# A change to a kernel

A Trainium2 kernel in raw Bass. Each change is traced through the code before it is run; then its result is given, and at the end why.

## The inputs

The reference program's inputs, by name, type and shape:

~~~text
L0_attn_hidden_states: float32 [4, 256, 512]
L0_attn_Wq: float32 [4096, 512]
L0_attn_Wk: float32 [1024, 512]
L0_attn_Wv: float32 [1024, 512]
L0_attn_Wo: float32 [512, 4096]
L0_attn_Wg: float32 [4096, 512]
L0_attn_Win: float32 [32, 512]
L0_attn_dt_bias: float32 [32]
L0_attn_A_log_bias: float32 [32]
L0_attn_gnorm_w: float32 [128]
L0_ffn_router_weight: float32 [64, 512]
L0_ffn_router_bias: float32 [64]
L0_ffn_expert_bias: float32 [64, 512]
L1_attn_in_proj_w: float32 [18560, 512]
L1_attn_conv_w: float32 [10240, 1, 4]
L1_attn_conv_b: float32 [10240]
L1_attn_dt_bias: float32 [128]
L1_attn_A_log: float32 [128]
L1_attn_D: float32 [128]
L1_attn_norm_w: float32 [8192]
L1_attn_out_proj_w: float32 [512, 8192]
L1_ffn_A: float32 [64, 16, 512]
L1_ffn_B: float32 [64, 512, 16]
L1_ffn_Wr: float32 [64, 512]
~~~

## The kernel

This version passes the check below. Parts that the changes do not touch are left out, as marked.

~~~python
from contextlib import ExitStack, contextmanager
import numpy as np
import concourse.bass as bass
from concourse import mybir
F32, F32R, BF16 = mybir.dt.float32, mybir.dt.float32r, mybir.dt.bfloat16
ALU = mybir.AluOpType
ACT = mybir.ActivationFunctionType
AX = mybir.AxisListType
ds = bass.ds
P = 128
NB, SEQ, HID = 4, 256, 512
TOK = NB * SEQ
NT = TOK // P
KC = HID // P
SLAB = 512
HALF = TOK // 2
EPS = 1e-5
HEAD = 32
H0, KV0, D0 = 32, 8, 128
REP0 = H0 // KV0
H1, P1, N1, G1 = 128, 64, 128, 8
# ... lines 22 to 24 left out
NE = 64
RANK = 16
NEG = -3.0e38
GATE_OUT = [("g", 0), ("g", 1), ("g", 2), ("g", 3), ("g", 4), ("o", 0), ("g", 5), ("o", 1),
            ("g", 6), ("o", 2), ("g", 7), ("o", 3), ("o", 4), ("o", 5), ("o", 6), ("o", 7)]
TURN = [4, 6, 8, 10, 11, 12, 13, 14]
# ... lines 31 to 33 left out
GRING = 5
def alone(eng):
    eng.nop(nofuse=True)
# ... lines 37 to 40 left out
def bc(ap, shape):
    return ap.unsqueeze(len(shape) - 1).broadcast_to(shape)
@contextmanager
def joined(nc, K):
    with ExitStack() as K.mem:
        K.block = K.mem.enter_context(nc.Block())
        yield
class Core:
    pass
def build(nc, d, out):
    K = Core()
    with ExitStack() as ctx:
        K.sems = []
# ... lines 54 to 57 left out
        def sb(name, shape, dt=F32):
            return ctx.enter_context(nc.sbuf_tensor(name, shape, dt))
        K.X = sb("X", [P, NT, HID])
        K.XTH = sb("XTH", [P, KC, TOK], F32R)
        K.XTL = sb("XTL", [P, KC, TOK], F32R)
        K.SH = [sb(f"slab_hi{i}", [P, KC, SLAB], F32R) for i in range(2)]
        K.SL = [sb(f"slab_lo{i}", [P, KC, SLAB], F32R) for i in range(2)]
        K.RAW = [sb(f"slab_raw{i}", [P, SLAB]) for i in range(KC)]
        K.ident = sb("ident", [P, P])
        K.st6 = sb("stats", [P, NT, 6])
        K.mv = sb("mean_var", [P, NT, 2])
        K.rstd = sb("rstd", [P, NT])
        K.mhalf = sb("minus_half", [P, NT])
        def bank(name):
            return ctx.enter_context(nc.psum_tensor(name, [P, SLAB], F32))
        K.PJ = [bank("proj0"), bank("proj1")]
        K.PT = bank("turned")
        K.PD = bank("decay")
        K.PY = bank("core_y")
        K.PO = bank("core_o")
        K.raw_loaded = [sem(f"raw_loaded{c}") for c in range(KC)]
        K.hi_done, K.lo_done = sem("hi_done"), sem("lo_done")
        K.unit_done = sem("unit_done")
        K.y_ready, K.turned = sem("y_ready"), sem("turned")
        K.ot_hi, K.ot_lo = sem("ot_hi"), sem("ot_lo")
        K.slab = K.unit = K.tile = 0
        S = {n: sem(n) for n in SEMS}
        K.S = S
        setup_phase(nc, K, d)
        rows = [nc.dram_tensor(f"rows_{n}", s, BF16, kind="Internal").ap() for n, s in
                (("g0", (3, NB, H0, SEQ)), ("n0", (NB, 3 * H0, SEQ)), ("r0", (NB, 3 * H0, SEQ)),
                 ("g1", (3, P, TOK)), ("n1", (3 * P, TOK)))]
        bc_scratch = nc.dram_tensor("bc_scratch", (2 * G1 * N1, TOK), F32, kind="Internal").ap()
# ... lines 91 to 96 left out
        with ExitStack() as mem:
            dt1 = mem.enter_context(nc.sbuf_tensor("dt1", [P, NT, P], F32))
            from_start = mem.enter_context(nc.sbuf_tensor("from_start", [P, NB, P], F32))
            to_end = mem.enter_context(nc.sbuf_tensor("to_end", [P, NB, P], F32))
            K.CW = mem.enter_context(nc.sbuf_tensor("conv_w", [P, (INTER + 2 * G1 * N1) // P, 4], F32))
# ... lines 102 to 117 stand in the diff
    + [f"{n}_{v}" for v in "01" for n in ("dt_ld", "dt_a", "dt_v", "dt_T", "dt_c", "dt_st")]
    + [f"{n}_{v}" for v in "01" for n in ("rt_ld", "rt_a", "rt_v", "rt_T", "rt_x")]
# ... lines 120 to 127 left out
def load_chunk(K, sp, n, c, src, width=SLAB):
    sp.wait_ge(K.lo_done, HEAD + KC * n + c - (KC - 1))
    sp.dma_start(K.RAW[c][:, 0:width], src).then_inc(K.raw_loaded[c], 16)
def split_hi(nc, K, act, n, par, c, last_unit, width=SLAB, scale=1.0):
    act.wait_ge(K.raw_loaded[c], HEAD + 16 * (n + 1))
    if c == 0:
        act.wait_ge(K.unit_done, HEAD + last_unit)
    if not isinstance(scale, float):
        alone(act)
    nc.scalar.activation(K.SH[par][:, c, 0:width], K.RAW[c][:, 0:width], ACT.Copy,
                         scale=scale).then_inc(K.hi_done, 1)
def split_lo(nc, K, dve, n, par, c, width=SLAB, scale=None):
    dve.wait_ge(K.hi_done, HEAD + KC * n + c + 1)
    hi = K.SH[par][:, c, 0:width].bitcast(F32)
    if scale is None:
        op = nc.vector.tensor_tensor(K.SL[par][:, c, 0:width], K.RAW[c][:, 0:width], hi, ALU.subtract)
    else:
        op = nc.vector.scalar_tensor_tensor(K.SL[par][:, c, 0:width], K.RAW[c][:, 0:width], scale, hi,
                                            ALU.mult, ALU.subtract)
    op.then_inc(K.lo_done, 1)
def unit(nc, K, pe, par, parts, wait_slab=None, wait_tile=None):
# ... lines 149 to 159 left out
def channel_parts(K, slot, block, half):
    def parts(c):
        a, b = slice(block * P, block * P + P), slice(half * HALF, half * HALF + HALF)
        return K.SH[slot][:, c, a], K.SL[slot][:, c, a], K.XTH[:, c, b], K.XTL[:, c, b]
    return parts
def token_parts(K, slot, t):
    def parts(c):
        a = slice(t * P, t * P + P)
        return K.XTH[:, c, a], K.XTL[:, c, a], K.SH[slot][:, c, :], K.SL[slot][:, c, :]
    return parts
def output_parts(K, slot, t):
    def parts(c):
        return K.OTH[t % 2][:, c, :], K.OTL[t % 2][:, c, :], K.SH[slot][:, c, :], K.SL[slot][:, c, :]
    return parts
# ... lines 174 to 177 left out
        tr = nc.tensor.transpose(K.PT[:, r * P:(r + 1) * P], src[:, r * P:(r + 1) * P], K.ident[:, :])
    tr.then_inc(K.turned, 1)
def tile_hi(nc, K, act, m, t, out_unit):
    act.wait_ge(K.turned, HEAD + m + 1)
    act.wait_ge(K.unit_done, HEAD + out_unit)
    nc.scalar.activation(K.OTH[t % 2][:, :, :].rearrange("p r n -> p (r n)"), K.PT[:, :], ACT.Copy).then_inc(K.ot_hi, 1)
def tile_lo(nc, K, dve, m, t):
    dve.wait_ge(K.ot_hi, HEAD + m + 1)
    return nc.vector.tensor_tensor(K.OTL[t % 2][:, :, :].rearrange("p r n -> p (r n)"), K.PT[:, :],
                                   K.OTH[t % 2][:, :, :].rearrange("p r n -> p (r n)").bitcast(F32),
                                   ALU.subtract).then_inc(K.ot_lo, 1)
def setup_phase(nc, K, d):
    S = K.S
# ... lines 191 to 203 left out
        def _(act):
            for s in rest[1::4]:
                act.sem_inc(s, HEAD)
        @block.tensor
        def _(pe):
            for s in rest[2::4]:
                pe.sem_inc(s, HEAD)
        @block.vector
        def _(dve):
            nc.vector.memset(K.mhalf[:, :], -0.5)
            for s in rest[3::4]:
                dve.sem_inc(s, HEAD)
def first_loads(K, sp, n, src, width):
    for c in range(KC):
        load_chunk(K, sp, n, c, src[:, c, :], width)
def first_hi(nc, K, act, n, last_unit, width):
    for c in range(KC):
        split_hi(nc, K, act, n, n % 2, c, last_unit, width=width)
def first_lo(nc, K, dve, n, width):
    for c in range(KC):
        split_lo(nc, K, dve, n, n % 2, c, width=width)
def stream_stats(nc, K, t, sem):
    nc.vector.bn_stats(K.st6[:, t, :], K.X[:, t, :]).then_inc(sem, 1)
def norm_phase(nc, K, v, src, stats_made):
    S = K.S
    stats, aggr, rs, xn, xnT, xh, xl = (S[f"{n}_{v}"] for n in ("stats", "aggr", "rs", "xn", "xnT", "xh", "xl"))
    N, U = K.slab, K.unit
    mem = K.mem
    ve = mem.enter_context(nc.sbuf_tensor(f"var_eps_{v}", [P, NT], F32))
    XN = [mem.enter_context(nc.sbuf_tensor(f"xn{i}_{v}", [P, HID], F32)) for i in range(4)]
    banks = [K.PJ[0], K.PJ[1], K.PY, K.PO]
    block = K.block
    @block.sync
    def _(sp):
        first_loads(K, sp, N, src, P)
# ... lines 239 to 267 left out
    def _(pool):
        pool.wait_ge(aggr, HEAD + NT)
        alone(pool)
        nc.gpsimd.tensor_scalar(ve[:, :], K.mv[:, :, 1], EPS, None, ALU.add).then_inc(rs, 1)
        pool.wait_ge(rs, HEAD + 1)
        alone(pool)
        nc.gpsimd.tensor_tensor(K.rstd[:, :], ve[:, :], K.mhalf[:, :], ALU.pow).then_inc(rs, 1)
    @block.tensor
    def _(pe):
        if not stats_made:
            pe.wait_ge(S["loaded2"], HEAD + 32)
        for t in range(NT):
            pe.wait_ge(xn, HEAD + t + 1)
            pe.wait_ge(xl, HEAD + t - 3)
            for c in range(KC):
                tr = nc.tensor.transpose(banks[t % 4][:, c * P:(c + 1) * P], XN[t % 4][:, c * P:(c + 1) * P], K.ident[:, :])
            tr.then_inc(xnT, 1)
    @block.scalar
    def _(act):
        first_hi(nc, K, act, N, U, P)
        for t in range(NT):
# ... lines 289 to 294 stand in the diff
    WIDE = TOK if layer else SEQ
    N, U = K.slab, K.unit
    mem = K.mem
    def sb(name, shape, dt=F32):
        return mem.enter_context(nc.sbuf_tensor(f"{name}_{layer}", shape, dt))
# ... lines 300 to 311 left out
    bias, alog, ea = sb("bias", [P, 1]), sb("alog", [P, 1]), sb("ea", [P, 1])
    block = K.block
# ... lines 314 to 336 left out
        for half in range(2):
# ... lines 338 to 402 left out
        def step(op):
            nonlocal n
            n += 1
            op.then_inc(vv, 1)
            dve.wait_ge(vv, HEAD + n)
# ... lines 408 to 439 left out
def attention_phase(nc, K, d, rows, dtk):
    S = K.S
    N, U, T = K.slab, K.unit, K.tile
    SLOTS, OFF = 28, 12
# ... lines 444 to 448 left out
    ended = {1: 0, 2: 4, 3: 12, 4: OFF + 11}
    slab_of = {"k": 0, "v": 0, "q": 1, "g": 2, "o": 3}
    out_slot = {t: OFF + GATE_OUT.index(("o", t)) for t in range(NT)}
    pairs = [(b, p) for b in range(NB) for p in range(3)]
    PAIRS = len(pairs)
    with ExitStack() as mem:
        def sb(name, shape, dt=F32):
            return mem.enter_context(nc.sbuf_tensor(f"at_{name}", shape, dt))
        PS = [K.PO, mem.enter_context(nc.psum_tensor("at_scores", [P, SLAB], F32))]
        PD = [K.PD, mem.enter_context(nc.psum_tensor("at_decay", [P, SLAB], F32))]
# ... lines 459 to 467 left out
        GT = [sb(f"gate{i}", [P, SLAB]) for i in range(GRING)]
# ... lines 469 to 472 left out
        K.OTH = [sb(f"oth{i}", [P, KC, P], F32R) for i in range(2)]
        K.OTL = [sb(f"otl{i}", [P, KC, P], F32R) for i in range(2)]
# ... lines 475 to 478 left out
        block = mem.enter_context(nc.Block())
# ... lines 480 to 709 left out
        def _(pool):
            def round_(g):
                m = T + NT * g
                for s, (kind, i) in enumerate(units):
# ... lines 714 to 746 left out
                    if 1 <= s < 13 and units[s - 1][0] in "kq":
# ... lines 748 to 750 left out
                        nc.gpsimd.tensor_tensor(rotated(s - 1, KL, QL), ropeA[q % 3][:, :],
                                                rotated(s - 1, KH, QH).bitcast(F32), ALU.subtract).then_inc(S["at_rope"], 1)
            with pool.Fori(0, KV0) as g:
                round_(g)
# ... lines 755 to 772 stand in the diff
    banks = [K.PT, K.PO]
    banks4 = [K.PJ[0], K.PJ[1], K.PY, K.PD]
# ... lines 775 to 789 stand in the diff
            pe.wait_ge(av, HEAD + i + 1)
# ... lines 791 to 816 stand in the diff
                                 bias=bias[:, :]).then_inc(av, 1)
        for i in range(2):
            act.wait_ge(tt, HEAD + i + 1)
            nc.scalar.activation(LG[:, 4 * i:4 * i + 4, :], banks[i][:, :].rearrange("p (t e) -> p t e", t=4)[:, :, 0:NE],
# ... lines 821 to 894 stand in the diff
    nc.scalar.activation(acc[:, :], bankp[:, :], ACT.Identity, bias=cb, scale=cw3).then_inc(inc, 1)
# ... lines 896 to 903 left out
def bc_phase(nc, K, d, scratch):
    S = K.S
    N, U = K.slab, K.unit
    mem = K.mem
    acc = [mem.enter_context(nc.sbuf_tensor(f"bc_acc{i}", [P, HALF], F32)) for i in range(4)]
    th = [mem.enter_context(nc.sbuf_tensor(f"bc_th{i}", [P, HALF], F32)) for i in range(2)]
    block = K.block
    first_block = 2 * INTER // 2 // P
    banks = [K.PJ[0], K.PJ[1], K.PY, K.PO]
# ... lines 913 to 929 left out
    def _(pe):
        with pe.Fori(0, 2) as i:
            for j in range(2):
                for u in range(8):
                    pe.wait_ge(S["bc_tap"], HEAD + 3 * (16 * i + 8 * j + u - 3))
                    unit(nc, K, pe, banks[u % 4], channel_parts(K, (N + j) % 2, u % 4, u // 4), wait_slab=N + 2 * i + j)
# ... lines 936 to 971 left out
    def _(pool):
        with pool.Fori(0, 2) as i:
            for u in range(0, 16, 2):
# ... lines 975 to 979 left out
                nc.gpsimd.tensor_tensor(w, w, a, ALU.mult).then_inc(S["bc_p"], 1)
                pool.wait_ge(S["bc_p"], HEAD + 8 * i + u // 2 + 1)
                alone(pool)
# ... lines 983 to 989 stand in the diff
    units = [("x", i) for i in range(8)] + GATE_OUT
# ... lines 991 to 993 left out
    ended = {1: 0, 2: 8, 3: OFF + 11}
    slab_of = {"x": 0, "g": 1, "o": 2}
    out_slot = {t: OFF + GATE_OUT.index(("o", t)) for t in range(NT)}
    HW = HH1 * P1
# ... lines 998 to 1007 stand in the diff
        BT, CT = sb("BT", [P, TOK]), sb("CT", [P, TOK])
        CBM = sb("CBM", [P, NT, P])
        CBO = sb("CBO", [P, NB, P])
        acc = [sb(f"acc{i}", [P, HALF]) for i in range(3)]
# ... lines 1012 to 1018 left out
        GT = [sb(f"gate{i}", [P, SLAB]) for i in range(GRING)]
        K.OTH = [sb(f"oth{i}", [P, KC, P], F32R) for i in range(2)]
        K.OTL = [sb(f"otl{i}", [P, KC, P], F32R) for i in range(2)]
        RHS = [sb(f"g_rows{i}", [P, HH1, SEQ], BF16) for i in range(2)]
        LHS = [sb(f"j_rows{i}", [P, 2, SEQ], BF16) for i in range(2)]
# ... lines 1024 to 1029 stand in the diff
            return ap.rearrange("g p n -> (g p) n")
        @block.sync
        def _(sp):
            def slab(q, j):
# ... lines 1034 to 1046 left out
            def group(g, last):
                for s in range(2):
# ... lines 1049 to 1056 left out
                    row_loads(q, 0)
                    row_loads(q, 1)
# ... lines 1059 to 1065 stand in the diff
            group(G1 - 1, True)
        @block.tensor
        def _(pe):
            def product(q, s, t):
# ... lines 1070 to 1081 left out
                if t % 2:
# ... lines 1083 to 1093 stand in the diff
                    if 4 <= sl < 12:
# ... lines 1095 to 1149 left out
                    if kind == "x":
                        unit(nc, K, pe, XB[i], channel_parts(K, slot, i % 4, i // 4), wait_slab=w)
                    elif kind == "g":
# ... lines 1153 to 1161 stand in the diff
        def _(act):
            act.wait_ge(S["mx_set"], HEAD + 1)
            def half(g, s, last):
                q = 2 * g + s
                n, u0, m = N + 3 * q, U + SLOTS * q, T + NT * q
# ... lines 1167 to 1176 stand in the diff
                        tile_hi(nc, K, act, m + t, t, prev)
# ... lines 1178 to 1192 left out
                    if r in SCORE1:
                        t = SCORE1.index(r)
                        for k in range(2):
                            act.wait_ge(S["mx_d"], HEAD + 16 * q + 2 * t + k + 1)
# ... lines 1197 to 1202 stand in the diff
                        if i == 3:
                            act.wait_ge(K.y_ready, HEAD + m)
# ... lines 1205 to 1229 left out
        def _(dve):
# ... lines 1231 to 1239 left out
            def half(g, s, last):
                q = 2 * g + s
                n, u0, m = N + 3 * q, U + SLOTS * q, T + NT * q
# ... lines 1243 to 1251 stand in the diff
                        i4 = (sl - 4) // 2
                        dve.wait_ge(S["mx_a"], HEAD + 3 * g + i4 + 1)
                        nc.vector.tensor_tensor(CBM[:, 4 * i4:4 * i4 + 4, :], K.PO[:, :].rearrange("p (t n) -> p t n", t=4),
# ... lines 1255 to 1260 left out
                        nc.vector.tensor_tensor(HD[t % 2][:, :], K.PY[:, :], HD[t % 2][:, :], ALU.add).then_inc(S["mx_yb"], 1)
# ... lines 1262 to 1279 left out
                    if 1 + POOL_SILU <= sl < 9:
                        dve.wait_ge(S["mx_th"], HEAD + NT * q + sl)
# ... lines 1282 to 1287 stand in the diff
                                                       ALU.add, ALU.mult).then_inc(S["mx_gate"], 1)
                    elif kind == "o" and s == 1:
                        dve.wait_ge(K.unit_done, HEAD + u0 + sl + 1)
                        dve.wait_ge(S["mx_acc0"], HEAD + NT * g + i + 1)
                        nc.vector.tensor_tensor(ACC[:, i, :], K.PJ[sl % 2][:, :], ACC[:, i, :], ALU.add).then_inc(S["mx_acc1"], 1)
                        dve.wait_ge(S["mx_acc1"], HEAD + NT * g + i + 1)
                        dve.wait_ge(S["mx_rs"], HEAD + 3 * (NT * g + i + 1))
                        nc.vector.scalar_tensor_tensor(K.X[:, i, :], ACC[:, i, :], R1[:, i:i + 1], K.X[:, i, :],
                                                       ALU.mult, ALU.add).then_inc(S["mx_x"], 1)
# ... lines 1297 to 1302 stand in the diff
            for s in range(2):
                half(G1 - 1, s, True)
# ... lines 1305 to 1311 stand in the diff
                for sl in range(SLOTS):
# ... lines 1313 to 1334 left out
                    if s == 1 and r in TURN:
# ... lines 1336 to 1340 left out
                        alone(pool)
                        nc.gpsimd.tensor_scalar(ms[:, t:t + 1], ms[:, t:t + 1], gain, 4 * EPS, ALU.mult, ALU.add).then_inc(S["mx_rs"], 1)
                        pool.wait_ge(S["mx_rs"], HEAD + 3 * (NT * g + t) + 2)
# ... lines 1344 to 1349 stand in the diff
                        hs = HS[:, t, :].rearrange("p (h n) -> p h n", h=HH1)
# ... lines 1351 to 1360 left out
                        pool.wait_ge(K.y_ready, HEAD + m + t - 1)
                        if t == 1:
                            pool.wait_ge(S["mx_hsT"], HEAD + NT * (q + 1))
# ... lines 1364 to 1391 stand in the diff
            for c in range(KC):
                load_chunk(K, sp, N + j, c, d["w_ab"][j, :, c, :])
        for t in range(NT):
            sp.wait_ge(S["ad_gate"], HEAD + NT + t + 1)
            sp.dma_start(out[t * P:(t + 1) * P, :], K.X[:, t, :]).then_inc(S["ad_st"], 16)
        sp.wait_ge(S["ad_st"], HEAD + 16 * NT)
    @block.tensor
# ... lines 1399 to 1448 stand in the diff
def slabs(w):
    n, rows = w.shape[0] // SLAB, SLAB
    return w.reshape(n, rows, KC, P).transpose(0, 3, 2, 1)
# ... lines 1452 to 1486 left out
        "w_r1": np.tile(narrow(a["L1_ffn_Wr"]), (1, 1, P // NE)),
# ... lines 1488 to 1491 left out
    sb = B.transpose(0, 2, 1).reshape(2, KC, P, HID).transpose(0, 2, 1, 3)
# ... lines 1493 to 1503 left out
~~~

## The check

Each version is built for the chip and then run in the instruction-level simulator with its race detector on. The run must end, and the outputs must be finite and agree with the reference within bounds. A version can fail by a data race, a semaphore race, a deadlock, NaN or inf, wrong values, a read of memory that it has not written, or a refusal by the build. The simulator fills memory that was never written with NaN and refuses most reads of bytes that still belong to an earlier tile. The race detector takes semaphore waits and drains, with what follows from them, as order. Queue order serves between TensorE's matmuls and transposes, except in the row-tile case below; on another engine it does not order a compute instruction's write after an earlier compute instruction's read, whatever the distance. It also counts as data races, when nothing orders them, two engines on one PSUM bank and 32-partition quadrant, reads included; two matmuls from different row tiles of one tiling mode into one bank and quadrant; and two Pool instructions in which different Q7 cores both read or both write the same 16 partitions, the cores being counted from each operand's start partition. A wait on an engine's compute instruction covers its earlier compute instructions. Most reads of SBUF or PSUM bytes last written under another tensor's name are refused, padding included.

## Change 1, to the kernel above

~~~diff
--- before.py
+++ after.py
@@ -102,16 +102,11 @@
             K.CB = mem.enter_context(nc.sbuf_tensor("conv_b", [P, (INTER + 2 * G1 * N1) // P], F32))
             with joined(nc, K):
                 norm_phase(nc, K, "b", d["w_r0"], True)
-                router_phase(nc, K, d, 0, None)
+                router_phase(nc, K, d)
                 norm_phase(nc, K, "c", d["w_dt1"], True)
                 decay_phase(nc, K, d, 1, rows[3:5], dt1, from_start, to_end, d["w_bc"][0], SLAB)
                 bc_phase(nc, K, d, bc_scratch)
-            mixer_phase(nc, K, d, rows[3:5], bc_scratch, dt1, from_start, to_end)
-        with joined(nc, K):
-            gates = K.mem.enter_context(nc.sbuf_tensor("adapter_gates", [P, NT, NE], F32))
-            norm_phase(nc, K, "d", d["w_r1"], True)
-            router_phase(nc, K, d, 1, gates)
-            adapter_phase(nc, K, d, gates, out)
+            mixer_phase(nc, K, d, rows[3:5], bc_scratch, dt1, from_start, to_end, out)
 SEMS = (
     ["loaded", "loaded2"]
     + [f"{n}_{v}" for v in "abcd" for n in ("stats", "aggr", "rs", "xn", "xnT", "xh", "xl")]
@@ -289,6 +284,36 @@
             act.wait_ge(xnT, HEAD + t + 1)
             nc.scalar.activation(K.XTH[:, :, t * P:(t + 1) * P],
                                  banks[t % 4][:, :].rearrange("p (c n) -> p c n", c=KC), ACT.Copy).then_inc(xh, 1)
+def tile_aggr(nc, K, dve, v, t):
+    dve.wait_ge(K.S[f"stats_{v}"], HEAD + t + 1)
+    nc.vector.bn_aggr(K.mv[:, t, :], K.st6[:, t, :]).then_inc(K.S[f"aggr_{v}"], 1)
+def tile_rstd(nc, K, pool, v, t, ve):
+    pool.wait_ge(K.S[f"aggr_{v}"], HEAD + t + 1)
+    alone(pool)
+    nc.gpsimd.tensor_scalar(ve[:, t:t + 1], K.mv[:, t, 1:2], EPS, None, ALU.add).then_inc(K.S[f"rs_{v}"], 1)
+    pool.wait_ge(K.S[f"rs_{v}"], HEAD + 2 * t + 1)
+    alone(pool)
+    nc.gpsimd.tensor_tensor(K.rstd[:, t:t + 1], ve[:, t:t + 1], K.mhalf[:, 0:1], ALU.pow).then_inc(K.S[f"rs_{v}"], 1)
+def tile_xn(nc, K, dve, v, t, xn):
+    dve.wait_ge(K.S[f"rs_{v}"], HEAD + 2 * t + 2)
+    dve.wait_ge(K.S[f"xnT_{v}"], HEAD + t - 3)
+    nc.vector.tensor_scalar(xn, K.X[:, t, :], K.mv[:, t, 0:1], K.rstd[:, t:t + 1],
+                            ALU.subtract, ALU.mult).then_inc(K.S[f"xn_{v}"], 1)
+def tile_xt_turn(nc, K, pe, v, t, xn, bank, lo_count):
+    pe.wait_ge(K.S[f"xn_{v}"], HEAD + t + 1)
+    pe.wait_ge(K.S[f"xl_{v}"], HEAD + lo_count)
+    for c in range(KC):
+        tr = nc.tensor.transpose(bank[:, c * P:(c + 1) * P], xn[:, c * P:(c + 1) * P], K.ident[:, :])
+    tr.then_inc(K.S[f"xnT_{v}"], 1)
+def tile_xt_hi(nc, K, act, v, t, bank):
+    act.wait_ge(K.S[f"xnT_{v}"], HEAD + t + 1)
+    nc.scalar.activation(K.XTH[:, :, t * P:(t + 1) * P], bank[:, :].rearrange("p (c n) -> p c n", c=KC),
+                         ACT.Copy).then_inc(K.S[f"xh_{v}"], 1)
+def tile_xt_lo(nc, K, dve, v, t, bank):
+    dve.wait_ge(K.S[f"xh_{v}"], HEAD + t + 1)
+    cols = slice(t * P, (t + 1) * P)
+    nc.vector.tensor_tensor(K.XTL[:, :, cols], bank[:, :].rearrange("p (c n) -> p c n", c=KC),
+                            K.XTH[:, :, cols].bitcast(F32), ALU.subtract).then_inc(K.S[f"xl_{v}"], 1)
 def decay_phase(nc, K, d, layer, rows, dtk, from_start, to_end, first, first_width):
     S = K.S
     ld, av, vv, tt, cc, st = (S[f"{n}_{layer}"] for n in ("dt_ld", "dt_a", "dt_v", "dt_T", "dt_c", "dt_st"))
@@ -755,18 +780,18 @@
     K.slab += 4 * KV0
     K.unit += SLOTS * KV0
     K.tile += NT * KV0
-def router_phase(nc, K, d, layer, gates):
+def router_phase(nc, K, d):
     S = K.S
-    ld, av, vv, tt, xs = (S[f"{n}_{layer}"] for n in ("rt_ld", "rt_a", "rt_v", "rt_T", "rt_x"))
+    ld, av, vv, tt, xs = (S[f"{n}_0"] for n in ("rt_ld", "rt_a", "rt_v", "rt_T", "rt_x"))
     N, U = K.slab, K.unit
     mem = K.mem
     def sb(name, shape, dt=F32):
-        return mem.enter_context(nc.sbuf_tensor(f"rt{layer}_{name}", shape, dt))
+        return mem.enter_context(nc.sbuf_tensor(f"rt0_{name}", shape, dt))
     bias = sb("bias", [P, 1])
     EB = sb("expert_bias", [P, HID])
     scT = sb("scores_T", [P, TOK])
     LG, E, R1, R2 = (sb(n, [P, NT, NE]) for n in ("scores", "exp", "rest", "rest2"))
-    top, top2 = sb("top", [P, NT, 8]), sb("top2", [P, NT, 8])
+    top = sb("top", [P, NT, 8])
     se, rs, ws = sb("sum", [P, NT]), sb("rsum", [P, NT]), sb("wsum", [P, NT])
     wT = sb("wT", [P, SLAB])
     wr, shift, gain = (sb(n, [P, NT]) for n in ("wr", "shift", "gain"))
@@ -775,15 +800,12 @@
     block = K.block
     @block.sync
     def _(sp):
-        if layer:
-            first_loads(K, sp, N + 1, d["w_ab"][0], SLAB)
-        if layer == 0:
-            sp.dma_start(bias[:, :], d["router_bias"]).then_inc(ld, 16)
-            for i in range(2):
-                sp.dma_start(EB[i * NE:(i + 1) * NE, :], d["expert_bias"]).then_inc(ld, 16)
+        sp.dma_start(bias[:, :], d["router_bias"]).then_inc(ld, 16)
+        for i in range(2):
+            sp.dma_start(EB[i * NE:(i + 1) * NE, :], d["expert_bias"]).then_inc(ld, 16)
     @block.tensor
     def _(pe):
-        pe.wait_ge(S["xl_d" if layer else "xl_b"], HEAD + NT)
+        pe.wait_ge(S["xl_b"], HEAD + NT)
         for half in range(2):
             unit(nc, K, pe, half, channel_parts(K, N % 2, 0, half), wait_slab=N)
         for i in range(2):
@@ -791,26 +813,21 @@
             for t in range(4):
                 tr = nc.tensor.transpose(banks[i][:, t * P:(t + 1) * P], scT[:, (4 * i + t) * P:(4 * i + t + 1) * P], K.ident[:, :])
             tr.then_inc(tt, 1)
-        if layer == 0:
-            pe.wait_ge(vv, HEAD + 10)
-            pe.wait_ge(av, HEAD + 4)
-            for t in range(4):
-                tr = nc.tensor.transpose(K.PT[:, t * P:(t + 1) * P], R2[:, 2 * t:2 * t + 2, :].rearrange("p t e -> p (t e)"), K.ident[:, :])
-            tr.then_inc(tt, 1)
-            pe.wait_ge(av, HEAD + 6)
-            pe.wait_ge(ld, HEAD + 48)
-            for t in range(NT):
-                pe.wait_ge(xs, HEAD + t - 3)
-                rows = slice((t % 2) * NE, (t % 2 + 1) * NE)
-                nc.tensor.matmul(banks4[t % 4][:, :], wT[rows, (t // 2) * P:(t // 2 + 1) * P], EB[rows, :],
-                                 start=True, stop=True).then_inc(tt, 1)
+        pe.wait_ge(vv, HEAD + 10)
+        pe.wait_ge(av, HEAD + 4)
+        for t in range(4):
+            tr = nc.tensor.transpose(K.PT[:, t * P:(t + 1) * P], R2[:, 2 * t:2 * t + 2, :].rearrange("p t e -> p (t e)"), K.ident[:, :])
+        tr.then_inc(tt, 1)
+        pe.wait_ge(av, HEAD + 6)
+        pe.wait_ge(ld, HEAD + 48)
+        for t in range(NT):
+            pe.wait_ge(xs, HEAD + t - 3)
+            rows = slice((t % 2) * NE, (t % 2 + 1) * NE)
+            nc.tensor.matmul(banks4[t % 4][:, :], wT[rows, (t // 2) * P:(t // 2 + 1) * P], EB[rows, :],
+                             start=True, stop=True).then_inc(tt, 1)
     @block.scalar
     def _(act):
-        if layer == 0:
-            act.wait_ge(ld, HEAD + 48)
-        else:
-            first_hi(nc, K, act, N + 1, U, SLAB)
-            act.wait_ge(xs, HEAD + 1)
+        act.wait_ge(ld, HEAD + 48)
         for half in range(2):
             act.wait_ge(K.unit_done, HEAD + U + half + 1)
             nc.scalar.activation(scT[:, half * HALF:(half + 1) * HALF], K.PJ[half][:, :], ACT.Identity,
@@ -821,74 +838,136 @@
                                  ACT.Copy).then_inc(av, 1)
         act.wait_ge(vv, HEAD + 2)
         nc.scalar.activation(E[:, :, :], LG[:, :, :], ACT.Exp).then_inc(av, 1)
-        if layer == 0:
-            act.wait_ge(tt, HEAD + 3)
-            nc.scalar.activation(wT[:, :], K.PT[:, :], ACT.Copy).then_inc(av, 1)
-            act.wait_ge(vv, HEAD + 13)
-            for t in range(NT):
-                nc.scalar.activation(K.X[:, t, :], K.X[:, t, :], ACT.Identity, bias=shift[:, t:t + 1],
-                                     scale=gain[:, t:t + 1]).then_inc(av, 1)
+        act.wait_ge(tt, HEAD + 3)
+        nc.scalar.activation(wT[:, :], K.PT[:, :], ACT.Copy).then_inc(av, 1)
+        act.wait_ge(vv, HEAD + 13)
+        for t in range(NT):
+            nc.scalar.activation(K.X[:, t, :], K.X[:, t, :], ACT.Identity, bias=shift[:, t:t + 1],
+                                 scale=gain[:, t:t + 1]).then_inc(av, 1)
     @block.vector
     def _(dve):
-        if layer:
-            nc.vector.memset(bias[:, :], 0.0).then_inc(xs, 1)
         n = 0
         def step(op):
             nonlocal n
             n += 1
             op.then_inc(vv, 1)
             dve.wait_ge(vv, HEAD + n)
-        if layer:
-            first_lo(nc, K, dve, N + 1, SLAB)
         dve.wait_ge(av, HEAD + 4)
         for t in range(NT):
             op = nc.vector.max(top[:, t, :], LG[:, t, :])
-        if layer:
-            op.then_inc(xs, 1)
-            dve.wait_ge(xs, HEAD + 2)
-            for t in range(NT):
-                op = nc.vector.match_replace(R1[:, t, :], top[:, t, :], LG[:, t, :], NEG)
         step(op)
         step(nc.vector.tensor_tensor(LG[:, :, :], LG[:, :, :], top[:, :, 0:1].broadcast_to([P, NT, NE]),
                                      ALU.subtract))
-        if layer == 0:
-            dve.wait_ge(av, HEAD + 5)
-            step(nc.vector.tensor_reduce(se[:, :], E[:, :, :], AX.X, ALU.add))
-            step(nc.vector.reciprocal(rs[:, :], se[:, :]))
-            for t in range(NT):
-                op = nc.vector.max(top[:, t, :], E[:, t, :])
-            step(op)
-            for t in range(NT):
-                op = nc.vector.match_replace(R1[:, t, :], top[:, t, :], E[:, t, :], 0.0)
-            step(op)
-            step(nc.vector.tensor_reduce(ws[:, :], top[:, :, :], AX.X, ALU.add))
-            step(nc.vector.tensor_tensor(ws[:, :], ws[:, :], rs[:, :], ALU.mult))
-            step(nc.vector.tensor_tensor(R1[:, :, :], E[:, :, :], R1[:, :, :], ALU.subtract))
-            step(nc.vector.tensor_tensor(R2[:, :, :], R1[:, :, :], bc(rs[:, :], [P, NT, NE]), ALU.mult))
-            step(nc.vector.tensor_tensor(wr[:, :], ws[:, :], K.rstd[:, :], ALU.mult))
-            step(nc.vector.scalar_tensor_tensor(shift[:, :], wr[:, :], -1.0, K.mv[:, :, 0], ALU.mult, ALU.mult))
-            step(nc.vector.tensor_scalar(gain[:, :], wr[:, :], 1.0, None, ALU.add))
-            for t in range(NT):
-                x = K.X[:, t, :]
-                dve.wait_ge(av, HEAD + 6 + t + 1)
-                dve.wait_ge(tt, HEAD + 3 + t + 1)
-                nc.vector.tensor_tensor(x, banks4[t % 4][:, :], x, ALU.add).then_inc(xs, 1)
-                dve.wait_ge(xs, HEAD + t + 1)
-                stream_stats(nc, K, t, S["stats_c"])
-        else:
-            for t in range(NT):
-                op = nc.vector.max(top2[:, t, :], R1[:, t, :])
-            step(op)
-            for t in range(NT):
-                op = nc.vector.match_replace(R2[:, t, :], top2[:, t, :], R1[:, t, :], NEG)
-            step(op)
-            dve.wait_ge(av, HEAD + 5)
-            step(nc.vector.scalar_tensor_tensor(R1[:, :, :].rearrange("p t e -> p (t e)"), R2[:, :, :].rearrange("p t e -> p (t e)"),
-                                                NEG, E[:, :, :].rearrange("p t e -> p (t e)"), ALU.is_equal, ALU.mult))
-            step(nc.vector.tensor_reduce(se[:, :], R1[:, :, :], AX.X, ALU.add))
-            step(nc.vector.tensor_scalar(ws[:, :], se[:, :], 0.5, None, ALU.mult))
-            step(nc.vector.reciprocal(rs[:, :], ws[:, :]))
-            step(nc.vector.tensor_tensor(gates[:, :, :], R1[:, :, :], bc(rs[:, :], [P, NT, NE]), ALU.mult))
+        dve.wait_ge(av, HEAD + 5)
+        step(nc.vector.tensor_reduce(se[:, :], E[:, :, :], AX.X, ALU.add))
+        step(nc.vector.reciprocal(rs[:, :], se[:, :]))
+        for t in range(NT):
+            op = nc.vector.max(top[:, t, :], E[:, t, :])
+        step(op)
+        for t in range(NT):
+            op = nc.vector.match_replace(R1[:, t, :], top[:, t, :], E[:, t, :], 0.0)
+        step(op)
+        step(nc.vector.tensor_reduce(ws[:, :], top[:, :, :], AX.X, ALU.add))
+        step(nc.vector.tensor_tensor(ws[:, :], ws[:, :], rs[:, :], ALU.mult))
+        step(nc.vector.tensor_tensor(R1[:, :, :], E[:, :, :], R1[:, :, :], ALU.subtract))
+        step(nc.vector.tensor_tensor(R2[:, :, :], R1[:, :, :], bc(rs[:, :], [P, NT, NE]), ALU.mult))
+        step(nc.vector.tensor_tensor(wr[:, :], ws[:, :], K.rstd[:, :], ALU.mult))
+        step(nc.vector.scalar_tensor_tensor(shift[:, :], wr[:, :], -1.0, K.mv[:, :, 0], ALU.mult, ALU.mult))
+        step(nc.vector.tensor_scalar(gain[:, :], wr[:, :], 1.0, None, ALU.add))
+        for t in range(NT):
+            x = K.X[:, t, :]
+            dve.wait_ge(av, HEAD + 6 + t + 1)
+            dve.wait_ge(tt, HEAD + 3 + t + 1)
+            nc.vector.tensor_tensor(x, banks4[t % 4][:, :], x, ALU.add).then_inc(xs, 1)
+            dve.wait_ge(xs, HEAD + t + 1)
+            stream_stats(nc, K, t, S["stats_c"])
+    K.slab += 1
+    K.unit += 2
+def adapter_router(nc, K, d, block, mem, gates, room, XN, XTB, XT_PREV, room_read, room_reads):
+    S = K.S
+    av, vv, tt, xs = (S[f"{n}_1"] for n in ("rt_a", "rt_v", "rt_T", "rt_x"))
+    N, U = K.slab, K.unit
+    def sb(name, shape, dt=F32):
+        return mem.enter_context(nc.sbuf_tensor(f"rt1_{name}", shape, dt))
+    scT = room[:, 0:2, :].rearrange("p t n -> p (t n)")
+    LG, E, R1, R2 = (room[:, 2 + i, :].rearrange("p (t e) -> p t e", t=NT) for i in range(4))
+    top, top2 = sb("top", [P, NT, 8]), sb("top2", [P, NT, 8])
+    se, rs, ws = sb("sum", [P, NT]), sb("rsum", [P, NT]), sb("wsum", [P, NT])
+    banks = [K.PT, K.PO]
+    last2 = (NT - 2, NT - 1)
+    @block.sync
+    def _(sp):
+        first_loads(K, sp, N + 1, d["w_ab"][0], SLAB)
+    @block.tensor
+    def _(pe):
+        for half in range(2):
+            t = last2[half]
+            tile_xt_turn(nc, K, pe, "d", t, XN[t % 4], XTB[t], XT_PREV[t])
+            if half == 0:
+                pe.wait_ge(S["mx_acc1"], HEAD + NT * G1 - 1)
+                pe.wait_ge(S["xl_d"], HEAD + NT // 2)
+            else:
+                pe.wait_ge(S["mx_acc1"], HEAD + NT * G1)
+                pe.wait_ge(S["xl_d"], HEAD + NT)
+            unit(nc, K, pe, half, channel_parts(K, N % 2, 0, half), wait_slab=N)
+        for i in range(2):
+            pe.wait_ge(av, HEAD + i + 1)
+            for t in range(4):
+                tr = nc.tensor.transpose(banks[i][:, t * P:(t + 1) * P], scT[:, (4 * i + t) * P:(4 * i + t + 1) * P], K.ident[:, :])
+            tr.then_inc(tt, 1)
+    @block.scalar
+    def _(act):
+        def scores(half):
+            act.wait_ge(K.unit_done, HEAD + U + half + 1)
+            nc.scalar.activation(scT[:, half * HALF:(half + 1) * HALF], K.PJ[half][:, :], ACT.Copy).then_inc(av, 1)
+        tile_xt_hi(nc, K, act, "d", last2[0], XTB[last2[0]])
+        first_hi(nc, K, act, N + 1, U, SLAB)
+        act.wait_ge(room_read, HEAD + room_reads)
+        scores(0)
+        tile_xt_hi(nc, K, act, "d", last2[1], XTB[last2[1]])
+        scores(1)
+        for i in range(2):
+            act.wait_ge(tt, HEAD + i + 1)
+            nc.scalar.activation(LG[:, 4 * i:4 * i + 4, :], banks[i][:, :].rearrange("p (t e) -> p t e", t=4)[:, :, 0:NE],
+                                 ACT.Copy).then_inc(av, 1)
+        act.wait_ge(vv, HEAD + 2)
+        nc.scalar.activation(E, LG, ACT.Exp).then_inc(av, 1)
+    @block.vector
+    def _(dve):
+        n = 0
+        def step(op):
+            nonlocal n
+            n += 1
+            op.then_inc(vv, 1)
+            dve.wait_ge(vv, HEAD + n)
+        tile_xt_lo(nc, K, dve, "d", last2[0], XTB[last2[0]])
+        split_lo(nc, K, dve, N + 1, (N + 1) % 2, 0)
+        tile_xn(nc, K, dve, "d", last2[1], XN[last2[1] % 4])
+        for c in range(1, KC):
+            split_lo(nc, K, dve, N + 1, (N + 1) % 2, c)
+        tile_xt_lo(nc, K, dve, "d", last2[1], XTB[last2[1]])
+        dve.wait_ge(av, HEAD + 4)
+        for t in range(NT):
+            op = nc.vector.max(top[:, t, :], LG[:, t, :])
+        op.then_inc(xs, 1)
+        dve.wait_ge(xs, HEAD + 1)
+        for t in range(NT):
+            op = nc.vector.match_replace(R1[:, t, :], top[:, t, :], LG[:, t, :], NEG)
+        step(op)
+        step(nc.vector.tensor_tensor(LG, LG, top[:, :, 0:1].broadcast_to([P, NT, NE]), ALU.subtract))
+        for t in range(NT):
+            op = nc.vector.max(top2[:, t, :], R1[:, t, :])
+        step(op)
+        for t in range(NT):
+            op = nc.vector.match_replace(R2[:, t, :], top2[:, t, :], R1[:, t, :], NEG)
+        step(op)
+        dve.wait_ge(av, HEAD + 5)
+        step(nc.vector.scalar_tensor_tensor(R1.rearrange("p t e -> p (t e)"), R2.rearrange("p t e -> p (t e)"),
+                                            NEG, E.rearrange("p t e -> p (t e)"), ALU.is_equal, ALU.mult))
+        step(nc.vector.tensor_reduce(se[:, :], R1, AX.X, ALU.add))
+        step(nc.vector.tensor_scalar(ws[:, :], se[:, :], 0.5, None, ALU.mult))
+        step(nc.vector.reciprocal(rs[:, :], ws[:, :]))
+        step(nc.vector.tensor_tensor(gates, R1, bc(rs[:, :], [P, NT, NE]), ALU.mult))
     K.slab += 1
     K.unit += 2
 def conv_start(nc, act, acc, bankp, cw3, cb, inc):
@@ -983,7 +1062,7 @@
                 nc.gpsimd.tensor_tensor(a, w, a, ALU.add).then_inc(S["bc_cm"], 1)
     K.slab += 4
     K.unit += 32
-def mixer_phase(nc, K, d, rows, scratch, dtk, from_start, to_end):
+def mixer_phase(nc, K, d, rows, scratch, dtk, from_start, to_end, out):
     S = K.S
     N, U, T = K.slab, K.unit, K.tile
     SLOTS, OFF = 24, 8
@@ -998,10 +1077,13 @@
     POOL_SILU = 6
     COLS = 4
     gain = 1.0 / (INTER // G1)
+    XT_PREV = [0, 1, 2, 0, 0, 3, 4, 5]
     with ExitStack() as mem:
         def sb(name, shape, dt=F32):
             return mem.enter_context(nc.sbuf_tensor(f"mx_{name}", shape, dt))
         PD = [K.PD, mem.enter_context(nc.psum_tensor("mx_decay1", [P, SLAB], F32))]
+        PX = mem.enter_context(nc.psum_tensor("mx_normed", [P, SLAB], F32))
+        XTB = [PX, PX, PX, PD[0], PD[1], PX, PD[0], PD[1]]
         XB = [K.PJ[0], PD[1], K.PJ[1], K.PY, PD[1], K.PJ[0], K.PJ[1], K.PY]
         HS = sb("HS", [P, NT, HW])
         ACC = sb("ACC", [P, NT, HID])
@@ -1024,6 +1106,8 @@
         tri = sb("tri", [P, P])
         DB, NW = sb("DB", [P, H1]), sb("NW", [P, INTER // P])
         SSQ, ms, R1 = sb("ssq", [P, 2, NT]), sb("ms", [P, NT]), sb("r1", [P, NT])
+        ve = sb("var_eps", [P, NT])
+        XN = [x[:, i * SLAB:(i + 1) * SLAB] for x in (BT, CT) for i in range(2)]
         block = mem.enter_context(nc.Block())
         G3, N3 = rows
         def whole(ap):
@@ -1059,7 +1143,10 @@
                     slab(q, 2)
                     row_loads(q, 2)
                     row_loads(q, 3)
-                    if not (last and s == 1):
+                    if last and s == 1:
+                        for c in range(KC):
+                            load_chunk(K, sp, N + 3 * q + 3, c, d["w_r1"][:, c, :], P)
+                    else:
                         slab(q, 3)
             with sp.Fori(0, G1 - 1) as g:
                 group(g, False)
@@ -1083,11 +1170,15 @@
                     pe.wait_ge(S["mx_xd"], HEAD + NB * q + b + 1)
                     pe.wait_ge(S["mx_to"], HEAD + NB * q + b)
                     nc.tensor.matmul(K.PO[:, :], CBO[:, b, :], XD[:, :, :], start=True, stop=True).then_inc(S["mx_pof"], 1)
-            def half(g, s):
+            def half(g, s, last):
                 q = 2 * g + s
                 n, m = N + 3 * q, T + NT * q
                 for sl, (kind, i) in enumerate(units):
                     r = sl - OFF
+                    if last and s == 1:
+                        for t in range(NT):
+                            if out_slot[t] + 2 == sl:
+                                tile_xt_turn(nc, K, pe, "d", t, XN[t % 4], XTB[t], XT_PREV[t])
                     if r in TURN:
                         t = TURN.index(r)
                         turn_tile(nc, K, pe, m + t, GT[t % GRING], K.ot_lo if t else S["mx_hs"], m + t if t else NT * q + 8)
@@ -1153,9 +1244,11 @@
                         unit(nc, K, pe, sl % 2, token_parts(K, slot, i), wait_slab=w)
                     else:
                         unit(nc, K, pe, sl % 2, output_parts(K, slot, i), wait_slab=w, wait_tile=m + i)
-            with pe.Fori(0, G1) as g:
+            with pe.Fori(0, G1 - 1) as g:
                 for s in range(2):
-                    half(g, s)
+                    half(g, s, False)
+            for s in range(2):
+                half(G1 - 1, s, True)
         def channel_scale(q, j, c):
             return NW[:, ds(4 * q + c, 1)] if j == 2 else None
         @block.scalar
@@ -1167,10 +1260,9 @@
                 for sl, (kind, i) in enumerate(units):
                     r = sl - OFF
                     for j, c in split.get(sl, []):
-                        if last and s == 1 and j == 3:
-                            continue
                         w = channel_scale(q, j, c)
-                        split_hi(nc, K, act, n + j, (N + s + j) % 2, c, u0 + ended[j], scale=1.0 if w is None else w)
+                        split_hi(nc, K, act, n + j, (N + s + j) % 2, c, u0 + ended[j], scale=1.0 if w is None else w,
+                                 width=P if last and s == 1 and j == 3 else SLAB)
                     if r in TURN:
                         t = TURN.index(r)
                         prev = u0 + out_slot[t - 2] + 1 if t >= 2 else u0 - SLOTS + out_slot[t + 6] + 1
@@ -1197,6 +1289,10 @@
                             nc.scalar.activation(PD[k][:, :], PD[k][:, :], ACT.Relu, scale=-1.0).then_inc(S["mx_rl"], 1)
                             act.wait_ge(S["mx_rl"], HEAD + 16 * q + 2 * t + k + 1)
                             nc.scalar.activation(PD[k][:, :], PD[k][:, :], ACT.Exp, scale=-1.0).then_inc(S["mx_e"], 1)
+                    if last and s == 1:
+                        for t in range(NT):
+                            if out_slot[t] + 2 == sl:
+                                tile_xt_hi(nc, K, act, "d", t, XTB[t])
                     if kind == "x":
                         act.wait_ge(K.unit_done, HEAD + u0 + sl + 1)
                         act.wait_ge(S["mx_hsT"], HEAD + NT * q + max(sl - 3, 0))
@@ -1243,9 +1339,8 @@
                 for sl, (kind, i) in enumerate(units):
                     r = sl - OFF
                     for j, c in split.get(sl, []):
-                        if last and s == 1 and j == 3:
-                            continue
-                        split_lo(nc, K, dve, n + j, (N + s + j) % 2, c, scale=channel_scale(q, j, c))
+                        split_lo(nc, K, dve, n + j, (N + s + j) % 2, c, scale=channel_scale(q, j, c),
+                                 width=P if last and s == 1 and j == 3 else SLAB)
                     if r in TURN:
                         tile_lo(nc, K, dve, m + TURN.index(r), TURN.index(r))
                     if s == 0 and sl in (4, 6):
@@ -1282,6 +1377,10 @@
                         dve.wait_ge(S["mx_cm"], HEAD + NT * q + sl - 1)
                         a = acc[(sl - 1) % 4][:, :]
                         nc.vector.scalar_tensor_tensor(a, TH[(sl - 1) % 2][:, :], 1.0, a, ALU.add, ALU.mult).then_inc(S["mx_cm"], 1)
+                    if last and s == 1:
+                        for t in range(NT):
+                            if out_slot[t] + 2 == sl:
+                                tile_xt_lo(nc, K, dve, "d", t, XTB[t])
                     if kind == "g":
                         dve.wait_ge(S["mx_gth"], HEAD + NT * q + i + 1)
                         nc.vector.scalar_tensor_tensor(GT[i % GRING][:, :], GT[i % GRING][:, :], 1.0, K.PJ[sl % 2][:, :],
@@ -1297,6 +1396,13 @@
                         if last:
                             dve.wait_ge(S["mx_x"], HEAD + NT * g + i + 1)
                             stream_stats(nc, K, i, S["stats_d"])
+                            tile_aggr(nc, K, dve, "d", i)
+                    if last and s == 1:
+                        for t in range(NT):
+                            if out_slot[t] + 1 == sl:
+                                if t == 0:
+                                    dve.wait_ge(S["mx_bt"], HEAD + G1)
+                                tile_xn(nc, K, dve, "d", t, XN[t % 4])
             with dve.Fori(0, G1 - 1) as g:
                 for s in range(2):
                     half(g, s, False)
@@ -1305,7 +1411,7 @@
         @block.gpsimd
         def _(pool):
             pool.wait_ge(S["mx_ld"], HEAD + 64)
-            def half(g, s):
+            def half(g, s, last):
                 q = 2 * g + s
                 m = T + NT * q
                 heads = ds(HH1 * q, HH1)
@@ -1344,6 +1450,10 @@
                         pool.wait_ge(S["mx_x"], HEAD + NT * g)
                         alone(pool)
                         nc.gpsimd.tensor_tensor(R1[:, t:t + 1], ms[:, t:t + 1], K.mhalf[:, 0:1], ALU.pow).then_inc(S["mx_rs"], 1)
+                    if last and s == 1:
+                        for t in range(NT):
+                            if out_slot[t] + 1 == sl:
+                                tile_rstd(nc, K, pool, "d", t, ve)
                     if r in SCORE1:
                         t = SCORE1.index(r)
                         b = t // 2
@@ -1364,28 +1474,31 @@
                         alone(pool)
                         nc.gpsimd.tensor_tensor(HD[t % 2][:, :].rearrange("p (h n) -> p h n", h=HH1), hs, bc(DB[:, heads], [P, HH1, P1]),
                                                 ALU.mult).then_inc(S["mx_hd"], 1)
-            with pool.Fori(0, G1) as g:
+            with pool.Fori(0, G1 - 1) as g:
                 for s in range(2):
-                    half(g, s)
-    K.slab += 6 * G1
-    K.unit += 2 * SLOTS * G1
-    K.tile += 2 * NT * G1
-def adapter_phase(nc, K, d, gates, out):
+                    half(g, s, False)
+            for s in range(2):
+                half(G1 - 1, s, True)
+            tile_rstd(nc, K, pool, "d", NT - 1, ve)
+        K.slab += 6 * G1
+        K.unit += 2 * SLOTS * G1
+        K.tile += 2 * NT * G1
+        gates = HS[:, 6, :].rearrange("p (t e) -> p t e", t=NT)
+        adapter_router(nc, K, d, block, mem, gates, HS, XN, XTB, XT_PREV, S["mx_hd"], 2 * NT * G1)
+        adapter_phase(nc, K, d, gates, out, block, GT, [K.PY, PX, PD[0], PD[1], K.PJ[0], K.PJ[1]])
+ORDER_AD = [[("g", 0), ("g", 1), ("g", 2), ("g", 3), ("g", 4), ("g", 5), ("g", 6), ("o", 0),
+             ("g", 7), ("o", 1), ("o", 2), ("o", 3), ("o", 4), ("o", 5), ("o", 6), ("o", 7)], GATE_OUT]
+TURN_AD = [[6, 7, 8, 10, 11, 12, 13, 14], TURN]
+def adapter_phase(nc, K, d, gates, out, block, GT, first_banks):
     S = K.S
     N, U, T = K.slab, K.unit, K.tile
     SLOTS = 16
-    out_slot = {t: GATE_OUT.index(("o", t)) for t in range(NT)}
     split = {c: (1, c) for c in range(4)}
     split.update({11 + c: (2, c) for c in range(4)})
     ended = {1: 0, 2: 11}
-    mem = K.mem
-    def sb(name, shape, dt=F32):
-        return mem.enter_context(nc.sbuf_tensor(f"ad_{name}", shape, dt))
-    GT = [sb(f"gate{i}", [P, SLAB]) for i in range(GRING)]
-    K.OTH = [sb(f"oth{i}", [P, KC, P], F32R) for i in range(2)]
-    K.OTL = [sb(f"otl{i}", [P, KC, P], F32R) for i in range(2)]
-    block = K.block
     n32 = SLAB // RANK
+    def bank(h, s):
+        return first_banks[s] if h == 0 and s < len(first_banks) else K.PJ[s % 2]
     @block.sync
     def _(sp):
         for j in range(1, 4):
@@ -1399,50 +1512,62 @@
     def _(pe):
         for h in range(2):
             n, m = N + 2 * h, T + NT * h
-            for s, (kind, i) in enumerate(GATE_OUT):
-                if s in TURN:
-                    t = TURN.index(s)
+            order = ORDER_AD[h]
+            for s, (kind, i) in enumerate(order):
+                if s in TURN_AD[h]:
+                    t = TURN_AD[h].index(s)
                     turn_tile(nc, K, pe, m + t, GT[t % GRING], K.ot_lo, m + t)
-                pk, pi = GATE_OUT[s - 2]
-                back = NT if s < 2 else 0
-                if pk == "g":
-                    pe.wait_ge(K.y_ready, HEAD + m + pi + 1)
+                if h == 0 and s == 0:
+                    pe.wait_ge(S["mx_yb"], HEAD + 2 * NT * G1)
+                elif h == 1 and s < 2:
+                    pe.wait_ge(S["ad_gate"], HEAD + ORDER_AD[0][SLOTS + s - 2][1] + 1)
+                elif h == 0 and s < 8:
+                    if s >= 6:
+                        pe.wait_ge(K.y_ready, HEAD + m + order[s - 2][1] + 1)
+                elif order[s - 2][0] == "g":
+                    pe.wait_ge(K.y_ready, HEAD + m + order[s - 2][1] + 1)
                 else:
-                    pe.wait_ge(S["ad_gate"], HEAD + NT * h + pi + 1 - back)
+                    pe.wait_ge(S["ad_gate"], HEAD + NT * h + order[s - 2][1] + 1)
                 if kind == "g":
-                    unit(nc, K, pe, s % 2, token_parts(K, N % 2, i), wait_slab=n)
+                    unit(nc, K, pe, bank(h, s), token_parts(K, N % 2, i), wait_slab=n)
                 else:
-                    unit(nc, K, pe, s % 2, output_parts(K, (N + 1) % 2, i), wait_slab=n + 1, wait_tile=m + i)
+                    unit(nc, K, pe, bank(h, s), output_parts(K, (N + 1) % 2, i), wait_slab=n + 1, wait_tile=m + i)
     @block.scalar
     def _(act):
         for h in range(2):
             n, u0, m = N + 2 * h, U + SLOTS * h, T + NT * h
-            for s, (kind, i) in enumerate(GATE_OUT):
+            order = ORDER_AD[h]
+            for s, (kind, i) in enumerate(order):
                 if s in split and not (h == 1 and split[s][0] == 2):
                     j, c = split[s]
                     split_hi(nc, K, act, n + j, (N + j) % 2, c, u0 + ended[j])
-                if s in TURN:
-                    t = TURN.index(s)
-                    prev = u0 + out_slot[t - 2] + 1 if t >= 2 else u0 - SLOTS + out_slot[t + 6] + 1
-                    tile_hi(nc, K, act, m + t, t, prev if h or t >= 2 else U)
+                if s in TURN_AD[h]:
+                    t = TURN_AD[h].index(s)
+                    if t >= 2:
+                        prev = u0 + order.index(("o", t - 2)) + 1
+                    else:
+                        prev = u0 - SLOTS + ORDER_AD[0].index(("o", t + 6)) + 1 if h else U
+                    tile_hi(nc, K, act, m + t, t, prev)
     @block.vector
     def _(dve):
+        dve.wait_ge(S["mx_q"], HEAD + 2 * NT * G1)
         for h in range(2):
             n, u0, m = N + 2 * h, U + SLOTS * h, T + NT * h
-            for s, (kind, i) in enumerate(GATE_OUT):
+            for s, (kind, i) in enumerate(ORDER_AD[h]):
                 if s in split and not (h == 1 and split[s][0] == 2):
                     j, c = split[s]
                     split_lo(nc, K, dve, n + j, (N + j) % 2, c)
-                if s in TURN:
-                    tile_lo(nc, K, dve, m + TURN.index(s), TURN.index(s))
+                if s in TURN_AD[h]:
+                    t = TURN_AD[h].index(s)
+                    tile_lo(nc, K, dve, m + t, t)
                 dve.wait_ge(K.unit_done, HEAD + u0 + s + 1)
                 if kind == "g":
                     dve.wait_ge(K.turned, HEAD + (m + before(i) + 1 if h or i >= GRING else T))
                     nc.vector.tensor_tensor(GT[i % GRING][:, :].rearrange("p (k r) -> p k r", r=RANK),
-                                            K.PJ[s % 2][:, :].rearrange("p (k r) -> p k r", r=RANK),
+                                            bank(h, s)[:, :].rearrange("p (k r) -> p k r", r=RANK),
                                             bc(gates[:, i, h * n32:(h + 1) * n32], [P, n32, RANK]), ALU.mult).then_inc(K.y_ready, 1)
                 else:
-                    nc.vector.tensor_tensor(K.X[:, i, :], K.PJ[s % 2][:, :], K.X[:, i, :], ALU.add).then_inc(S["ad_gate"], 1)
+                    nc.vector.tensor_tensor(K.X[:, i, :], bank(h, s)[:, :], K.X[:, i, :], ALU.add).then_inc(S["ad_gate"], 1)
     K.slab += 4
     K.unit += 2 * SLOTS
     K.tile += 2 * NT
~~~

### Trace

1. The diff, in its order.
 - `build`: router layer 1, norm "d" and the adapter's separate block go; the mixer gets `out`.
 - Six `tile_*` helpers: `K.mv`, `K.rstd`, `XN`, a bank, `K.XTH`/`K.XTL`, and the semaphores `aggr_d`, `rs_d`, `xn_d`, `xnT_d`, `xh_d`, `xl_d`.
 - `router_phase`: layer 0 only.
 - `adapter_router`: score buffers in `HS`, banks PJ, PT and PO.
 - Mixer: bank `PX`, `ve`, `XN` over `BT`/`CT`, slab `w_r1`, per-tile norm in the last half, last group of PE and Pool peeled.
 - `adapter_phase`: mixer's `GT`/`OTH`/`OTL`, six first banks, new orders.

2. Space. Permanent PSUM banks are PJ0, PJ1, PT, PD, PY and PO; `mx_decay1` makes seven and `mx_normed` eight. The Trainium skill's PSUM page gives 8 banks, so it fits. The attention banks sit in their own closed stack. SBUF in the mixer grows by `ve` (32 B), `top` and `top2` (512 B) and three `[P, NT]` tensors (96 B). The total cannot be formed, because lines 1012 to 1018 are left out. `XN` and the router arrays add nothing.

3. Slab numbering. In the last half q = 15, so j = 3 is slab N+48, and `K.slab += 6 * G1` makes that the router's N. The writer's slot is (N+1+3)%2 = N%2, which is the router's `N % 2`. Width is P on load, hi and lo, and the unit reads `block*P` = 0 to P. Chunk 0 waits for unit u0+OFF+11 = u0+19; the last gate, g7, is at sl 18, hence unit 19. Slab N+1 waits for `unit_done` ≥ U, all mixer units. The slots agree.

4. Per-tile schedule. `out_slot` = 13, 15, 17, 19, 20, 21, 22, 23. `tile_xn` and `tile_rstd` run at 14, 16, 18, 20, 21, 22, 23, with tile 7 in the tail. Turns run at 15, 17, 19, 21, 22, 23, with tiles 6 and 7 in `adapter_router`. Every tile is covered once.

5. Can an XT bank be overwritten early? `XTB` = PX, PX, PX, PD0, PD1, PX, PD0, PD1. Tile 1 needs `xl_d` 1, tile 2 needs 2, tile 5 follows tile 2 (3), tile 6 follows 3 (4), tile 7 follows 4 (5). `XT_PREV` is exactly [0,1,2,0,0,3,4,5]. DVE's lo waits for `xh`, so `xl` covers the ACT read too.

6. First norm use of PD0, at sl 21: are the decay tiles finished? PE waits for `xn_d` ≥ 4, incremented by DVE at the end of sl 20, covering all earlier DVE work. The last decay must feed tile 7, turned at r = 14 (sl 22). `SCORE1` and the DVE readers of `PD` are left out; the printed lines show no later user.

7. Does writing `K.XTH` early damage gate operands? Tile 0 is rewritten at sl 15, while g0 ran at 8; tile 5 at 23, g5 at 14. The x units, which read every column, end at sl 7. ACT waits for `xnT`, a PE instruction issued after those matmuls, and the check counts its earlier ones as covered. DVE inherits that through `xh`.

8. `XN` over `BT`/`CT`. Four 512-column views, same tensor names, so no foreign-name read. Tile 0 waits for `mx_bt` ≥ HEAD+G1; its increment is left out. DVE has waited on `mx_a` up to 3g+i4+1 when evacuating `CBM` in s = 0, after PE's score products of slots 4 and 6. Reuse at tile 4 waits for `xnT_d` ≥ 1, PE's read of tile 0.

9. Can the new waits cycle? Pool at sl 14 waits for `aggr_d` 1, made by DVE at sl 13 after `mx_rs` of tile 0, which Pool issued at sl 12 (`TURN[0]` = 4). Middle: Pool sl 20 needs tile 3, DVE sl 19, whose `mx_rs` came at Pool sl 18. Last: tile 6 at Pool sl 23 needs DVE sl 22; its `mx_rs` came at 21. PE sl 15 needs DVE sl 14 only. DVE's lo at sl 15 needs ACT sl 15, which needs PE's first instructions of sl 15. All these arrows point back or along the slot.

10. Tail. PE turns tile 6 (`xn` 7 from DVE sl 23), then waits for `mx_acc1` ≥ 63 and `xl_d` ≥ 4; half 0 reads tiles 0 to 3 and writes PJ0, whose last user, o6 at sl 22, is count 56+7 = 63. ACT does hi 6, the four splits, `scores(0)`, hi 7. DVE does lo 6, split 0, xn 7 (Pool's trailing `tile_rstd`), splits 1 to 3, lo 7. `scores(0)` needs only half 0, so hi 7 follows, then `xl_d` 8 releases half 1 into PJ1, whose last read is count 64. No ring forms.

11. `HS` as room: HW = 512, so two planes give `scT` 1024 columns and each other plane is 8×64. ACT waits for `mx_hd` ≥ 128 (8 per half, 16 halves) and for PE's router unit. DVE's first write there follows `av` ≥ 4, so it inherits both. `gates` is plane 6, untouched by planes 0 to 5.

12. Router steps: the old `bias` memset increment is gone, and the wait falls from `xs` 2 to 1 to match. Zero bias becomes `ACT.Copy`, the same value. `vv` 2 still follows the subtract that Exp reads.

13. Adapter banks. s = 0 takes PY after `mx_yb` 128; s = 1 PX, s = 2 PD0 and s = 3 PD1 follow PE's own `xl_d` ≥ 8; s = 4, 5 follow `av` 1 and 2. s = 6 on PJ0 waits for g4's `y_ready`, s = 7 for g5's. s = 9 waits for o0's `ad_gate`. For h = 1, s = 0, 1 wait for o6 and o7, counts 7 and 8. PT's reuse by turn 0 follows `y_ready`, issued by DVE after `av` 4, which covers the score read of PT.

14. Does g5 at slot 5 deadlock against turn 0 at slot 6? DVE waits for tile 0's turn; PE issues unit 5 without a wait, then turn 0 first thing in slot 6, needing `y_ready` of g0 only. DVE slot 6 does `tile_lo(0)` before its g6 wait for turn 1; turn 1 at PE slot 7 needs that `ot_lo`. g7 at slot 8 likewise needs turn 2, after `tile_lo(1)` at DVE slot 7. This takes `before(i)` as the tile previously in the ring slot; its body is left out. `tile_hi(2)` waits for unit 8 (o0 at slot 7), already issued. It runs.

15. Same-engine write after read on DVE: the adapter rewrites `K.X[:, i]`, earlier read by `tile_xn`. DVE has waited for `xh_d` 8, which follows `xnT` and `xn`, and `tile_aggr` waited for the stats read. `GT` follows `turned` ≥ T and `mx_q` 128. These close.

16. Weighing. No printed line gives a fault. The riskiest access is the transpose into PD0 at sl 21, closed by `xn_d` ≥ 4 covering earlier DVE reads, subject to the hidden `SCORE1`. The rest of the doubt is in `mx_bt` and the unsummed SBUF. The forecast is a pass.

Verdict before the run: it passes the check (chance of passing: 76 in 100).

### Result

The version passed the check. It also gave the right result on a Trainium2 chip.

## Why change 1 passed

A near version deadlocked:

~~~text
DeadlockException: Deadlock detected!
simulate(): machine quiescent with 6 timeline(s) still parked — deadlock:
  Core 0: DVE waits for PL, PL waits for PE, PE waits for DVE.
  The program has branches, so an instruction said to be still to come may never run.
  Core 0: DVE is stuck at I-12357 (EventSemaphore, just before kernel.py:300): rs_d (Sem136) is 32 and must be >= 34. PL I-13524 (TensorScalarPtr, kernel.py:293) would add 1, but comes 5 instructions after I-13517, where PL is stuck; 15 more instructions would add to it.
[cut]
~~~

From that version to this one:

~~~diff
--- before.py
+++ after.py
@@ -1451,4 +1451,8 @@
                         alone(pool)
                         nc.gpsimd.tensor_tensor(R1[:, t:t + 1], ms[:, t:t + 1], K.mhalf[:, 0:1], ALU.pow).then_inc(S["mx_rs"], 1)
+                    if last and s == 1:
+                        for t in range(NT):
+                            if out_slot[t] + 1 == sl:
+                                tile_rstd(nc, K, pool, "d", t, ve)
                     if r in SCORE1:
                         t = SCORE1.index(r)
@@ -1471,8 +1475,4 @@
                         nc.gpsimd.tensor_tensor(HD[t % 2][:, :].rearrange("p (h n) -> p h n", h=HH1), hs, bc(DB[:, heads], [P, HH1, P1]),
                                                 ALU.mult).then_inc(S["mx_hd"], 1)
-                    if last and s == 1:
-                        for t in range(NT):
-                            if out_slot[t] + 1 == sl:
-                                tile_rstd(nc, K, pool, "d", t, ve)
             with pool.Fori(0, G1 - 1) as g:
                 for s in range(2):
~~~

The easiest place to break was Pool's order inside a slot of the last half. In slot 14 the DVE's `tile_xn` for tile 0 waits for `rs_d` ≥ 32 + 2 = 34, which only Pool's `tile_rstd` supplies. Here `tile_rstd` stands before `if r in SCORE1:`. Its own outside wait, `aggr_d` ≥ HEAD+1, is met by DVE work of slot 13, so it cannot be held up by that block.

The near version put the same call after the block. Its message shows `rs_d` still at 32, with Pool stuck 5 instructions before the `TensorScalarPtr` that opens `tile_rstd`. Of the waits in slot 14's `SCORE1` block (t = 4), the one still open is `mx_pof` ≥ HEAD+NB*q+2, which PE raises in slot 16. The message says Pool waits for PE there and PE for DVE. PE's wait is likely `xn_d` in `tile_xt_turn` at slot 15, ahead of PE work that Pool needs. The rule, from code and message: an in-order engine must issue what another engine waits for before a wait that needs work which itself waits for that result.

The trace in hindsight. Step 9 decided it: `aggr_d` 1 from DVE slot 13, then `rs_d`, then PE's turn at slot 15. It did not place `tile_rstd` against the waits of the `SCORE1` block in the same Pool slot, which is where the near version hung, so the real risk was only partly closed. Steps 6, 8, 11 and 14 leaned on left-out lines (`SCORE1`, the `mx_bt` increment, `HH1`, `before`). The pass settles, for this check, the SBUF total of step 2, the `mx_bt` wait and the reuse of the PD banks; the right result on the chip agrees.

To carry over. When a per-tile step is slipped into a fixed slot loop over several engines, place it inside each in-order engine's slot and check every wait ahead of it: none may need work that itself waits for the new step's result.
